# A change to a kernel

A Trainium2 kernel in raw Bass for eight cores. Each change is traced through the code before it is run; then its result is given, and at the end why.

## The inputs

From the reference program:

~~~python
kernel_name = 'mk_hybrid_d1_jaxref_1024_caf3f5'
~~~

The reference program's inputs, by name, type and shape, before any split over the cores:

~~~text
L0_attn_a_x: float32 [8, 4096, 1024]
L0_attn_a_proj_q: float32 [8, 1024, 128]
L0_attn_a_proj_k: float32 [1024, 128]
L0_attn_a_proj_v: float32 [1024, 128]
L0_attn_a_proj_o: float32 [8, 1024, 128]
L0_attn_b_Wk: float32 [1024, 1024]
L0_attn_b_bk: float32 [1024]
L0_attn_b_Wv: float32 [1024, 1024]
L0_attn_b_bv: float32 [1024]
L0_attn_b_ln_g: float32 [1024]
L0_attn_b_ln_b: float32 [1024]
L0_attn_b_Wo: float32 [1024, 1024]
L0_attn_b_bo: float32 [1024]
L0_ffn_w_gate: int32 [3072, 1024]
L0_ffn_w_up: int32 [3072, 1024]
L0_ffn_w_down: int32 [1024, 3072]
~~~

## The kernel

This version passes the check below. Parts that the changes do not touch are left out, as marked.

~~~python
import numpy as np
from contextlib import ExitStack
import concourse.bass as bass
import concourse.mybir as mybir
from concourse.bass_utils import run_bass_kernel_spmd
F32 = mybir.dt.float32
BF16 = mybir.dt.bfloat16
I32 = mybir.dt.int32
AF = mybir.ActivationFunctionType
ALU = mybir.AluOpType
AX = mybir.AxisListType
S, D, HID, NH, DK = 4096, 1024, 3072, 8, 128
NT = S // 128
NQ = 8
# ... lines 15 to 31 left out
DVE_T = []
BATCH = ([(j, 1) for j in range(8)], [(j, 1) for j in range(8, 11)] + [(j, i) for j in range(11, 16) for i in range(2)])
SQ_AT = 8
NPA = len(POOL_T) - 1
# ... lines 36 to 41 stand in the diff
class Slots:
    def __init__(self, sems):
        self.sems, self.n, self.at = sems, [0] * len(sems), {}
    def count(self, key, i):
        self.n[i] += 16
        self.at[key] = (self.sems[i], self.n[i])
        return self.sems[i]
    def wait(self, E, key):
        E.wait_ge(*self.at[key])
def build():
    nc = bass.Bass("TRN2", target_bir_lowering=False, dynamic_dma_scratch_size=16384)
    dx0 = nc.dram_tensor("x0", [S, D], F32, kind="ExternalInput")
# ... lines 54 to 57 left out
    dWk = nc.dram_tensor("Wk", [128, 8 * D], F32, kind="ExternalInput")
    dbk = nc.dram_tensor("bk", [1, D], F32, kind="ExternalInput")
    dWv = nc.dram_tensor("Wv", [128, 8 * D], F32, kind="ExternalInput")
# ... lines 61 to 63 left out
    dWo = nc.dram_tensor("Wo", [128, 8 * D], F32, kind="ExternalInput")
    dbo = nc.dram_tensor("bo", [1, D], F32, kind="ExternalInput")
    dwgu = nc.dram_tensor("wgu", [128, 48 * 1024], I32, kind="ExternalInput")
    dwd = nc.dram_tensor("wd", [128, 24 * 1024], I32, kind="ExternalInput")
    dy = nc.dram_tensor("y", [S, D], F32, kind="ExternalOutput")
    dx1 = nc.dram_tensor("x1s", [S, D], F32)
    dx2 = nc.dram_tensor("x2s", [S, D], F32)
    dx3 = nc.dram_tensor("x3s", [S, D], F32)
    dwgu16 = nc.dram_tensor("wgu16", [128, 48 * 1024], BF16)
    dwd16 = nc.dram_tensor("wd16", [128, 24 * 1024], BF16)
    with ExitStack() as g:
        T = lambda *a: g.enter_context(nc.sbuf_tensor(*a))
# ... lines 76 to 81 stand in the diff
        big = T("big", [128, 8 * S], BF16)
        wr = [big[:, i * 2048:(i + 1) * 2048] for i in range(NWR)]
        lnT, xnT, hact = big[:, 12288:16384], big[:, 16384:20480], big[:, 20480:32768]
        x1v = [big[:, 20480 + i * 2048:22528 + i * 2048].bitcast(F32) for i in range(4)]
        gb = [T(f"gb{i}", [128, 512], BF16) for i in range(2)]
        bns = [T(f"bns{i}", [128, 12], F32) for i in range(2)]
        mvB, rstdB, nmrB = T("mvB", [128, 2 * NT], F32), T("rstdB", [128, NT], F32), T("nmrB", [128, NT], F32)
# ... lines 89 to 95 stand in the diff
        mvB_ok, rstdB_ok, nmrB_ok = sem("b_mvB"), sem("b_rstdB"), sem("b_nmB")
        gu_ok = sem("b_gu")
        silu_ok = sem("b_silu")
        h_ok = sem("b_h")
        pos_ok = sem("a_pos")
        resa_ok = sem("a_res")
        def wload(E, m):
            i = m % 36
            src = dwgu16[:, i * 2048:(i + 1) * 2048] if i < 24 else dwd16[:, (i - 24) * 2048:(i - 23) * 2048]
            E.dma_start(wr[m % NWR], src).then_inc(wl.count(m, m % NWR), 16)
# ... lines 106 to 109 left out
        def gate_up_chunk(E, k, m):
            wl.wait(E, m)
            for o in (0, 1024):
                for c in range(8):
                    i = E.matmul(ps[k % 2][:, o // 2:o // 2 + 512], wr[m % NWR][:, o + c * 128:o + c * 128 + 128],
                                 lnT[:, c * 512:(c + 1) * 512], start=(c == 0), stop=(c == 7))
            i.then_inc(gu_ok, 1)
        cast = Slots([sem("w_cast0"), sem("w_cast1")])
        NCAST = 18
        def stage_a():
            with ExitStack() as aw:
                TA = lambda *a: aw.enter_context(nc.sbuf_tensor(*a))
                xT = big
                K_fm = TA("K_fm", [128, S], BF16)
                Vt = TA("Vt", [128, NT * 128], BF16)
                pq_sb = TA("pq_sb", [128, NH * 1024], BF16)
                pk_sb = TA("pk_sb", [128, 1024], BF16)
                pv_sb = TA("pv_sb", [128, 1024], BF16)
                poT = TA("poT", [128, NH * 1024], BF16)
                Q_all = [TA(f"Q_all{i}", [128, NH * 512], BF16) for i in range(2)]
                O_st = [TA(f"O_st{i}", [128, NH * 512], BF16) for i in range(2)]
                NPT, NXB = 11, 6
                xb = [TA(f"xa{i}", [128, D], F32) for i in range(NXB)]
                xn = [TA(f"xna{i}", [128, D], BF16) for i in range(3)]
                bns = [TA(f"bnsa{i}", [128, 12], F32) for i in range(2)]
                mv = TA("mva", [128, 2 * NT], F32)
                rstd = TA("rstda", [128, NT], F32)
                nmr = TA("nmra", [128, NT], F32)
                PT = [TA(f"PT{i}", [128, 1024], BF16) for i in range(NPT - 3)] + [pk_sb, pv_sb, xn[2]]
                accp = [xb[4][:, 0:512], xb[4][:, 512:1024]]
                accd = xb[5][:, 0:512]
                part = [xn[0][:, 0:512], xn[0][:, 512:1024], xn[1][:, 0:512]]
                sq = TA("sq", [128, 512], BF16)
# ... lines 143 to 149 stand in the diff
                mxq = TA("mxq", [128, 1], F32)
                bnd = TA("bnd", [128, 1], F32)
                negc = [TA(f"negc{i}", [128, 1], F32) for i in range(2)]
                psL = ps[0:2]
                psO = [ps[2][:, 0:512], ps[2][:, 512:1024]]
                psS, psF = ps[3][:, 0:512], ps[3][:, 512:1024]
                ylast = [psF, psS, psO[0], psO[1]]
                xq = [pq_sb[:, i * 1024:(i + 1) * 1024] for i in range(4)]
                psT = [psL[1][:, i * 512:(i + 1) * 512].bitcast(BF16) for i in range(2)]
                const_ok = sem("a_const")
                pkv_ok = sem("a_pkv")
                pql = Slots([sem(f"a_pq{i}") for i in range(2)])
                po_ok = sem("a_po")
                xl = Slots([sem(f"a_xl{i}") for i in range(NXB)])
                xs = Slots([sem(f"a_xs{i}") for i in range(NXB)])
# ... lines 165 to 172 left out
                ap_ok = sem("a_ap")
# ... lines 174 to 200 left out
                res_ok = resa_ok
                CONSTS = 6
                def xt_out(t):
                    return bass.AP(xT, t * 128, [[8 * S, 128], [S, 8], [1, 128]])
                def sync(E):
                    def xload(t):
                        if t >= NXB:
                            E.wait_ge(ap_ok, t - NXB + 1)
                        E.dma_start(xb[t % NXB][:, :], dx0[t * 128:(t + 1) * 128, :]).then_inc(
                            xl.count(("n", t), t % NXB), 16)
# ... lines 211 to 214 left out
                    for b in range(NQ):
                        for tt in range(4):
                            t = 4 * b + tt
                            if t < 4:
                                E.wait_ge(ap_ok, NT)
                            else:
                                xs.wait(E, t - 4)
                            E.dma_start(xb[tt][:, :], dx0[t * 128:(t + 1) * 128, :]).then_inc(
                                xl.count(("r", t), tt), 16)
                        if b == NQ - 2:
                            E.wait_ge(qps_ok, NQ * NH)
                            for i in range(4):
                                xs.wait(E, i)
                                E.dma_start(x1v[i], dx1[i * 128:(i + 1) * 128, :]).then_inc(x1l.count(i, i), 16)
                        for tt in range(4):
                            t = 4 * b + tt
# ... lines 231 to 242 stand in the diff
                    E.dma_start(pv_sb[:, :], dpv[:, :]).then_inc(pkv_ok, 16)
                    E.memset(ones2d[:, :], 1.0).then_inc(const_ok, 1)
                    E.memset(triu[:, :], 0.0).then_inc(const_ok, 1)
                    E.memset(ident[:, :], 1.0).then_inc(const_ok, 1)
                    E.wait_ge(const_ok, 4)
                    E.affine_select(out=ident[:, :], in_=ident[:, :], compare_op=ALU.is_equal, fill=0.0,
# ... lines 249 to 260 left out
                    def qsquare(n, blocks=NQ):
# ... lines 262 to 269 left out
                    for u in range(3, SLOTS):
# ... lines 271 to 275 left out
                        if u < 11:
                            E.wait_ge(ap_ok, 2 * u - 2)
                            if u >= 5:
                                pql.wait(E, u - 5)
                            h = slice((u - 3) * 1024, (u - 2) * 1024)
                            E.dma_start(pq_sb[:, h], dpq[:, h]).then_inc(pql.count(u - 3, u % 2), 16)
                    E.dma_start(poT[:, :], dpo[:, :]).then_inc(po_ok, 16)
                    def castw(n):
                        src, dst, i = (dwgu, dwgu16, n) if n < 12 else (dwd, dwd16, n - 12)
                        if n >= 2:
                            cast.wait(E, n - 2)
                        E.dma_start(dst[:, i * 4096:(i + 1) * 4096],
                                    src[:, i * 4096:(i + 1) * 4096]).then_inc(cast.count(n, n % 2), 16)
# ... lines 289 to 299 left out
                    E.wait_ge(ap_ok, NT)
                    for n in range(NQ * NH):
# ... lines 302 to 307 left out
                        if n == NQ * NH - NH:
                            E.wait_ge(qps_ok, NQ * NH)
                            cast.wait(E, NCAST - 2)
                            cast.wait(E, NCAST - 1)
                        if NQ * NH - NH <= n < NQ * NH - NH + NWR:
                            wload(E, n - (NQ * NH - NH))
                def vector(E):
                    def stats(t):
                        xl.wait(E, ("n", t))
# ... lines 317 to 327 left out
                    def knorm(b):
                        E.wait_ge(kn_ps, b + 1)
                        E.tensor_reduce(kmax[:, b:b + 1], psF[:, :], AX.X, ALU.max).then_inc(kn_ok, 1)
# ... lines 331 to 340 left out
                    def bound_sq(b):
# ... lines 342 to 344 left out
                        E.wait_ge(kn_ok, NQ + 1)
# ... lines 346 to 398 left out
                    def scale(n, i):
# ... lines 400 to 407 left out
                    def yout(n, ps):
                        t, ds = n // 2, n % 2
                        if ds == 0:
                            xl.wait(E, ("r", t))
                        E.wait_ge(y_ok, n + 1)
                        xh = xb[t % 4][:, ds * 512:ds * 512 + 512]
                        E.tensor_tensor(xh, ps, xh, ALU.add).then_inc(res_ok, 1)
                    E.wait_ge(pos_ok, 1)
                    E.tensor_copy(rpos[:, :], posi[:, :]).then_inc(pos_ok, 1)
                    for u in range(SLOTS):
# ... lines 418 to 422 left out
                        if 1 <= u <= 16:
                            E.wait_ge(tr_ok, 2 * u)
                            E.tensor_copy(xt_out(2 * u - 1), psT[1]).then_inc(xTd_ok, 1)
                        for h in QHEADS.get(u - 1, ()):
# ... lines 427 to 429 left out
                    E.wait_ge(kn_ok, NQ)
# ... lines 431 to 433 left out
                    E.wait_ge(ap_ok, NT)
                    for n in range(NQ * NH):
                        b, h = n // NH, n % NH
                        if n >= NH + 1:
                            yout(n - NH - 1, psF[:, :])
                        if n:
                            sums(n - 1)
                            scale(n - 1, 0)
                            scale(n - 1, 1)
                        if b + 1 < NQ:
                            qout(n + NH, psF)
# ... lines 445 to 450 stand in the diff
                            qnorm(n + NH, psF)
                        if h == NH - 1 and b + 1 < NQ:
                            bound_sq(b + 1)
                        for i in range(max(1, len(DVE_T) - 1), len(DVE_T) + 1 if DVE_T else 0):
                            dadd(n, i)
                        if h == NH - 1 and b + 1 < NQ:
                            bound(b + 1)
                        split(n)
                        if n in (NQ * NH - 7, NQ * NH - 6):
                            for t in range(2 * (n - NQ * NH + 7), 2 * (n - NQ * NH + 8)):
                                x1l.wait(E, t)
# ... lines 462 to 468 left out
                        if n == NQ * NH - 4:
# ... lines 470 to 472 left out
                    yout(NQ * NH - NH - 1, psF[:, :])
                    n = NQ * NH - 1
                    sums(n)
                    product(E, 0)
                    for i in range(4):
                        scale(n, i)
# ... lines 479 to 482 left out
                def scalar(E):
                    E.wait_ge(pos_ok, 2)
                    E.activation(rpos[:, :], rpos[:, :], AF.Ln, bias=0.0, scale=1.0).then_inc(pos_ok, 1)
                    E.wait_ge(pos_ok, 3)
                    E.activation(rpos[:, :], rpos[:, :], AF.Exp, bias=0.0, scale=-0.5).then_inc(pos_ok, 1)
                    E.wait_ge(const_ok, 1)
                    def kout(b):
                        E.wait_ge(kps_ok, b + 1)
                        E.activation(K_fm[:, b * 512:(b + 1) * 512], psL[0][:, 0:512], AF.Identity,
                                     bias=0.0, scale=1.0).then_inc(k_ok, 1)
                    def vout(b):
                        E.wait_ge(vps_ok, b + 1)
                        E.activation(Vt[:, b * 512:(b + 1) * 512], psL[0][:, 512:1024], AF.Identity,
                                     bias=0.0, scale=1.0).then_inc(v_ok, 1)
                    def qout(h):
                        E.wait_ge(qps_ok, h + 1)
                        E.activation(Q_all[0][:, h * 512:(h + 1) * 512], psO[h % 2][:, :], AF.Identity,
                                     bias=0.0, scale=1.0).then_inc(q_ok, 1)
                    def apply(t):
# ... lines 502 to 504 left out
                        E.activation(xn[t % 3][:, :], xb[t % NXB][:, :], AF.Identity, bias=nmr[:, t:t + 1],
                                     scale=rstd[:, t:t + 1]).then_inc(ap_ok, 1)
                    def istd(u):
                        E.wait_ge(mv_ok, 2 * u + 2)
                        E.activation(rstd[:, 2 * u:2 * u + 2], mv[:, 4 * u + 1:4 * u + 4:2], AF.Ln, bias=ceps[:, :],
                                     scale=1.0).then_inc(lnx_ok, 1)
                        E.wait_ge(lnx_ok, u + 1)
                        E.activation(rstd[:, 2 * u:2 * u + 2], rstd[:, 2 * u:2 * u + 2], AF.Exp, bias=0.0,
                                     scale=-0.5).then_inc(rstd_ok, 1)
                    for u in range(SLOTS):
# ... lines 515 to 519 left out
                        if 1 <= u <= 16:
                            E.wait_ge(tr_ok, 2 * u - 1)
                            E.activation(xt_out(2 * u - 2), psT[0], AF.Identity, bias=0.0, scale=1.0).then_inc(xTa_ok, 1)
# ... lines 523 to 528 left out
                    def root(b):
                        E.wait_ge(csq_ok, b + 1)
                        E.activation(bnd[:, :], bnd[:, :], AF.Ln, bias=0.0, scale=1.0).then_inc(cln_ok, 1)
                        E.wait_ge(cln_ok, b + 1)
                        E.activation(bnd[:, :], bnd[:, :], AF.Exp, bias=0.0, scale=0.5).then_inc(crt_ok, 1)
                    root(0)
                    for b in range(NQ):
                        E.wait_ge(negc_ok, b + 1)
                        for e in range(128 * b, 128 * b + 128):
# ... lines 538 to 549 left out
                            E.activation(PT[e % NPT][:, :], psL[e % 2][:, :], AF.Exp, bias=negc[b % 2][:, :],
                                         scale=1.0).then_inc(exp_ok, 1)
                            if e == 16 * (NQ * NH - 5) + 8:
                                E.wait_ge(mvB_ok, 4)
                                E.activation(rstdB[:, 0:4], mvB[:, 1:8:2], AF.Ln, bias=ceps[:, :],
                                             scale=1.0).then_inc(lnx0_ok, 1)
                                E.wait_ge(lnx0_ok, 1)
                                E.activation(rstdB[:, 0:4], rstdB[:, 0:4], AF.Exp, bias=0.0,
                                             scale=-0.5).then_inc(rstdB_ok, 1)
                            if e // 16 == NQ * NH - 3 and e % 4 == 1:
                                i = e % 16 // 4
                                E.wait_ge(nmrB_ok, 1)
                                E.activation(xq[i], x1v[i], AF.Identity, bias=nmrB[:, i:i + 1],
                                             scale=rstdB[:, i:i + 1]).then_inc(ap0_ok, 1)
                def tensor(E):
# ... lines 565 to 575 left out
                    def knorm(b):
                        E.wait_ge(ksq_ok, b + 1)
                        E.wait_ge(kn_ok, b)
                        E.matmul(psF[:, :], ones2d[:, :], sq[:, :], start=True, stop=True).then_inc(kn_ps, 1)
                    def turn(t):
                        E.wait_ge(ap_ok, t + 1)
                        if t >= 2:
                            E.wait_ge(xTd_ok if t % 2 else xTa_ok, t // 2)
                        for c in range(8):
                            i = E.transpose(psT[t % 2][:, c * 128:(c + 1) * 128], xn[t % 3][:, c * 128:(c + 1) * 128],
                                            ident[:, :])
                        i.then_inc(tr_ok, 1)
# ... lines 588 to 611 left out
                    for u in range(1, SLOTS):
# ... lines 613 to 632 left out
                        for h in QHEADS.get(u, ()):
                            pql.wait(E, h)
# ... lines 635 to 637 left out
                    E.wait_ge(k_ok, NQ)
                    E.wait_ge(v_ok, NQ)
# ... lines 640 to 681 left out
                    def yproj(n, ps, hs):
                        b, nsub, ds = n // 8, n % 8 // 2, n % 2
                        for h in hs:
                            i = E.matmul(ps, O_st[b % 2][:, h * 512 + nsub * 128:h * 512 + nsub * 128 + 128],
                                         poT[:, h * 1024 + ds * 512:h * 1024 + ds * 512 + 512],
# ... lines 687 to 691 left out
                    E.wait_ge(kn_ok, NQ)
                    qk(0)
                    qk(1)
                    for e in range(1024):
# ... lines 696 to 699 left out
                        if j in QSTEP and n + NH < NQ * NH:
                            if j == 1 and n > NH:
                                E.wait_ge(res_ok, n - NH)
                            elif j == 1 and n:
                                E.wait_ge(qn_ok, n + NH)
                            qproj(n + NH, psF, QSTEP[j])
# ... lines 706 to 712 stand in the diff
                                E.wait_ge(o_ok, 4 * NH * (n // NH))
                                if n + NH < NQ * NH:
                                    E.wait_ge(qn_ok, n + NH + 1)
                                else:
                                    E.wait_ge(res_ok, n - NH)
                            yproj(n - NH, psF[:, :], YSTEP[j])
                        if j == 0 and n:
                            batch(n - 1, 1)
                        if j == 8:
# ... lines 722 to 729 stand in the diff
                        gate_up_chunk(E, k, k)
                    E.wait_ge(o_ok, 4 * NQ * NH)
                    for g in range(8):
                        n = NQ * NH - NH + g
                        if g == 0:
                            E.wait_ge(res_ok, n)
                        if g >= 4:
                            E.wait_ge(res_ok, n - 3)
                        yproj(n, ylast[g % 4], range(NH))
                def stored(E):
                    E.wait_ge(res_ok, 2 * NT)
                    for t in range(NT - 4, NT):
                        xs.wait(E, t)
                return sync, gpsimd, vector, scalar, tensor, stored
        def stage_bcd(stored):
            with ExitStack() as bw:
                TB = lambda *a: bw.enter_context(nc.sbuf_tensor(*a))
                NP, NX, NXN = 16, 5, 4
# ... lines 748 to 752 left out
                xn = [TB(f"xn{i}", [128, D], BF16) for i in range(NXN)]
                zT = TB("zT", [128, 4096], BF16)
# ... lines 755 to 759 left out
                mv = {"B": mvB, **{s: TB(f"mv{s}", [128, 2 * NT], F32) for s in "1r2"}}
                rstd = {"B": rstdB, **{s: TB(f"rstd{s}", [128, NT], F32) for s in "1r2"}}
                nmr = {"B": nmrB, **{s: TB(f"nmr{s}", [128, NT], F32) for s in "1r2"}}
# ... lines 763 to 765 left out
                bkp = TB("bkp", [128, 1024], BF16)
                bvp = TB("bvp", [128, 1024], BF16)
                bias = TB("bias", [128, 1024], BF16)
                gcol = TB("gcol", [128, 8], F32)
# ... lines 770 to 781 stand in the diff
                pos2_ok = sem("b_pos2")
                dn_ok = sem("b_dn")
                y_ok = sem("b_y")
                res_ok = sem("b_res")
                bn_ok = sem("b_bn")
                mv_ok = {"B": mvB_ok, **{s: sem(f"b_mv{s}") for s in "1r2"}}
                lnx_ok = sem("b_lnx")
                rstd_ok = {"B": rstdB_ok, **{s: sem(f"b_rstd{s}") for s in "1r2"}}
                nmr_ok = {"B": nmrB_ok, **{s: sem(f"b_nm{s}") for s in "1r2"}}
                r1p_ok = sem("b_r1p")
                ap_ok = sem("b_ap")
                bias_ps = sem("b_biasps")
                bias_ok = sem("b_bias")
                gs_ok = sem("b_gs")
                kv_ps = sem("b_kvps")
# ... lines 797 to 802 left out
                mem_ok = sem("b_mem")
                cu_ok = sem("b_cu")
                vs_ok = sem("b_vs")
                rs_ok = sem("b_rsp")
                pj_ok = sem("b_pj")
                ts_ok = sem("b_ts")
                x3_ok = sem("b_x3")
                def fronts(p):
                    return 6 <= p <= 13
                def mids(p):
                    return 7 <= p <= 14
                def norm_block(p):
                    return p - 6 if 7 <= p <= 13 else None
                xn_at, xb_at = {}, {}
# ... lines 817 to 827 left out
                xb_key = list(xb_at)
                def xbuf(s, t):
                    return xb[xb_at[s, t] % NX]
                def tcols(dst, t):
                    if dst is zT:
                        return bass.AP(zT, t % 4 * 128, [[4096, 128], [512, 8], [1, 128]])
                    return bass.AP(big, (12288 if dst is lnT else 16384) + t % 4 * 128,
                                   [[8 * S, 128], [512, 8], [1, 128]])
                def plane(buf, comp):
                    return bass.AP(buf, comp * 256, [[4096, 128], [1024, 4], [1, 256]])
                def flat(buf):
                    return bass.AP(buf, 0, [[1024, 128], [256, 4], [1, 256]])
                def rows(t):
                    return slice(t % NT * 128, t % NT * 128 + 128)
                def sync(E):
                    def xload(s, t):
                        n = xb_at[s, t]
                        if n >= NX:
                            s0, t0 = xb_key[n - NX]
                            if s0 == "e":
                                xs.wait(E, t0)
                                E.wait_ge(ap_ok, xn_at["2", t0] + 1)
                            else:
                                E.wait_ge(ap_ok, xn_at[s0, t0] + 1)
                        if s == "1":
                            rs.wait(E, (t // 4, 0, t % 4))
# ... lines 854 to 864 stand in the diff
                            rs.wait(E, (p - (ds == 0), 1 - ds, i))
                        if p >= 8 and ds == 0:
                            xs.wait(E, t - NT)
                        E.dma_start(xr[i][:, :], (dx1 if p < 8 else dx3)[rows(t), ds * 512:ds * 512 + 512]).then_inc(
                            rl.count((p, ds, i), i), 16)
                    def rstore(p, ds, i):
                        E.wait_ge(res_ok, 8 * p + 4 * ds + i + 1)
                        E.dma_start((dx2 if p < 8 else dy)[rows(4 * p + i), ds * 512:ds * 512 + 512],
                                    xr[i][:, :]).then_inc(rs.count((p, ds, i), i), 16)
                    stored(E)
                    for p in range(NP):
# ... lines 876 to 903 stand in the diff
                            rload(p, 1, i)
                        if p == 5:
# ... lines 906 to 918 stand in the diff
                        rs.wait(E, (NP - 1, 1, i))
                def gpsimd(E):
                    stored(E)
                    E.memset(onesq[:, :], 1.0).then_inc(one_ok, 1)
                    for m in range(NWR, 36 * NP):
                        p, i = (m - NWR) // 36, (m - NWR) % 36
                        if i < 24:
                            E.wait_ge(gu_ok, 24 * p + i + 1)
                        elif i % 6 == 5:
# ... lines 928 to 931 left out
                        if m == 36:
                            for dst, src in ((bcol, dlnb), (gcol, dlng)):
                                E.dma_start(dst[:, :], src[:, :]).then_inc(cwo_ok, 16)
                            for dst, src in ((bkp, dbk), (bvp, dbv), (carry, dbo)):
                                E.dma_start(dst[:, :], bass.AP(src, 0, [[0, 128], [1, 1024]])).then_inc(cwo_ok, 16)
                        if m % 5 == 0 and 40 <= m < 160:
                            j = (m - 40) // 5
                            dst, src = ((Wgo, dWo), (Wk, dWk), (Wv, dWv))[j // 8]
                            c = slice(j % 8 * 1024, j % 8 * 1024 + 1024)
                            E.dma_start(dst[:, c], src[:, c]).then_inc(cwo_ok if j < 8 else cwk_ok, 16)
                def vector(E):
# ... lines 943 to 951 left out
                    def xstats(s, t):
                        xl.wait(E, (s, t))
                        stats(s, t, xbuf(s, t))
                    def negmean(s, t, n, count):
                        E.wait_ge(mv_ok[s], t + n)
                        E.wait_ge(rstd_ok[s], count)
                        E.scalar_tensor_tensor(nmr[s][:, t:t + n], mv[s][:, 2 * t:2 * t + 2 * n:2], -1.0,
                                               rstd[s][:, t:t + n], ALU.mult, ALU.mult).then_inc(nmr_ok[s], 1)
                    def residual(p, ds, i):
                        rl.wait(E, (p, ds, i))
                        E.wait_ge(y_ok, 8 * p + 4 * ds + i + 1)
                        E.scalar_tensor_tensor(xr[i][:, :], psY[i][:, :], S127, xr[i][:, :],
                                               ALU.mult, ALU.add).then_inc(res_ok, 1)
# ... lines 965 to 978 left out
                    def bound(b, i):
                        if i == 0:
                            E.wait_ge(kn_ok, 4 * b + 4)
                        if i == 12 and b:
                            E.wait_ge(ap_ok, xn_at["r", 4 * b - 1] + 1)
                        quat(QUAT_BOUND, i, 2 * b, vals, bb)
                    def retrieve(b, i):
                        if i == 0:
                            E.wait_ge(mem_ok, 4 * b + 4)
                        quat(QUAT_RETR, i, 2 * b + 1, vals, bb)
                    def keyval(t):
# ... lines 990 to 992 left out
                        for j, (dst, brow) in enumerate(((keys, bkp), (vals, bvp))):
                            E.wait_ge(kv_ps, 2 * t + j + 1)
# ... lines 995 to 1013 left out
                    def remember(t):
                        E.wait_ge(mem_ps, t + 1)
                        if t:
                            E.wait_ge(cu_ok, t)
                        E.tensor_tensor(vals[:, t % 4 * 1024:t % 4 * 1024 + 1024], psX[0][:, :], carry[:, :],
                                        ALU.add).then_inc(mem_ok, 1)
                        E.wait_ge(mem_ok, t + 1)
                        E.tensor_tensor(carry[:, :], psX[1][:, :], carry[:, :], ALU.add).then_inc(cu_ok, 1)
# ... lines 1022 to 1030 left out
                    def base(t):
                        xt = xbuf("e", t)
                        xl.wait(E, ("e", t))
# ... lines 1034 to 1036 left out
                    def rest(t):
                        xt = xbuf("e", t)
                        E.wait_ge(ts_ok, t + 1)
                        E.wait_ge(pj_ok, t + 1)
# ... lines 1041 to 1044 left out
                        i.then_inc(x3_ok, 1)
                        E.wait_ge(x3_ok, t + 1)
# ... lines 1047 to 1053 left out
                    for p in range(NP):
# ... lines 1055 to 1089 left out
                        if p == 3:
                            E.wait_ge(cwo_ok, 16 * 13)
                            E.tensor_copy(bass.AP(sc[0], 0, [[1024, 128], [128, 8], [1, 128]]),
                                          bass.AP(bcol, 0, [[8, 128], [1, 8], [0, 128]])).then_inc(bias_ok, 1)
# ... lines 1094 to 1100 left out
                        if p == 3:
                            for ds in range(2):
                                h = slice(ds * 512, ds * 512 + 512)
                                E.wait_ge(bias_ps, ds + 1)
                                E.tensor_tensor(bias[:, h], psX[0][:, h], carry[:, h], ALU.add).then_inc(bias_ok, 1)
                            E.wait_ge(bias_ok, 3)
                            E.memset(carry[:, :], 0.0).then_inc(bias_ok, 1)
                            E.wait_ge(bias_ok, 4)
# ... lines 1109 to 1117 left out
                        if fronts(p):
# ... lines 1119 to 1124 left out
                        if fronts(p):
                            for i in range(NB0 - 4, NB0):
                                bound(p - 6, i)
                def scalar(E):
                    nl = 0
                    def root(s, t, n):
# ... lines 1131 to 1136 left out
                        E.activation(r, mv[s][:, 2 * t + 1:2 * t + 2 * n:2], AF.Ln, bias=ceps[:, :],
                                     scale=1.0).then_inc(lnx_ok, 1)
                        nl += 1
                        E.wait_ge(lnx_ok, nl)
                        E.activation(r, r, AF.Exp, bias=0.0, scale=-0.5).then_inc(rstd_ok[s], 1)
                    def apply(s, t, src, count):
# ... lines 1143 to 1157 stand in the diff
                            k = 24 * p + hc
                            E.wait_ge(gu_ok, k + 1)
                            if k >= 2:
                                E.wait_ge(h_ok, k - 1)
                            E.activation(gb[k % 2][:, :], ps[k % 2][:, 0:512], AF.Silu, bias=0.0,
                                         scale=S127).then_inc(silu_ok, 1)
# ... lines 1164 to 1169 left out
                            if mids(p) and norm_block(p):
                                f = norm_block(p)
                                if hc == HM + 8:
                                    root("1", 4 * f, 4)
                                if HM + 10 <= hc < HM + 14:
# ... lines 1175 to 1182 stand in the diff
                                E.activation(Wgo[:, c * 1024:(c + 1) * 1024], Wgo[:, c * 1024:(c + 1) * 1024],
                                             AF.Identity, bias=0.0, scale=gcol[:, c:c + 1]).then_inc(gs_ok, 1)
                        if mids(p):
                            root("r", 4 * b, 4)
# ... lines 1187 to 1197 stand in the diff
                            E.activation(rn[:, :], rn[:, :], AF.Ln, bias=0.0, scale=1.0).then_inc(nrl, 1)
                            E.wait_ge(nrl, 2 * f + 1)
                            E.activation(rn[:, :], rn[:, :], AF.Exp, bias=0.0, scale=-0.5).then_inc(nrl, 1)
                def tensor(E):
                    def gate_up(p, hc):
                        k = 24 * p + hc
                        if hc < 2:
                            E.wait_ge(res_ok, 8 * p - 2 + 2 * hc)
# ... lines 1206 to 1211 stand in the diff
                            wl.wait(E, m)
                            if ds == 0 and g == 5:
                                E.wait_ge(h_ok, 24 * p + 24)
                            for nsub in range(4):
                                if g == 0 and ds == 0:
# ... lines 1217 to 1220 left out
                                elif g == 0:
                                    E.wait_ge(res_ok, 8 * p + nsub + 1)
# ... lines 1223 to 1225 left out
                                                 hact[:, hc * 512 + nsub * 128:hc * 512 + nsub * 128 + 128],
                                                 wr[m % NWR][:, j * 512:(j + 1) * 512],
                                                 start=(hc == 0), stop=(hc == 23), skip_group_check=True)
                                if g == 5:
# ... lines 1230 to 1238 stand in the diff
                            E.wait_ge(kv_ok, 8 * (t // 4 + 2) - 1 + t % 4)
                        for ds in range(2):
                            h = slice(ds * 512, ds * 512 + 512)
                            for c in range(8):
                                i = E.matmul(pt[:, h], zT[:, c * 512 + t % 4 * 128:c * 512 + t % 4 * 128 + 128],
                                             Wgo[:, c * 1024 + ds * 512:c * 1024 + ds * 512 + 512],
# ... lines 1245 to 1251 stand in the diff
                            for ds in range(2):
                                h = slice(ds * 512, ds * 512 + 512)
                                for c in range(8):
                                    i = E.matmul(psX[j][:, h],
                                                 xnT[:, c * 512 + t % 4 * 128:c * 512 + t % 4 * 128 + 128],
                                                 w[:, c * 1024 + ds * 512:c * 1024 + ds * 512 + 512],
                                                 start=(c == 0), stop=(c == 7))
                            i.then_inc(kv_ps, 1)
# ... lines 1260 to 1269 stand in the diff
                                             start=True, stop=True, skip_group_check=True)
                        m.then_inc(mem_ps, 1)
                    for p in range(NP):
                        b = p - 7
                        if p == 7:
                            E.wait_ge(one_ok, 1)
                        for hc in range(24):
                            if p or hc >= 3:
# ... lines 1278 to 1286 stand in the diff
                                                 Wgo[:, c * 1024 + ds * 512:c * 1024 + ds * 512 + 512],
                                                 start=(c == 0), stop=(c == 7), skip_group_check=True)
                                i.then_inc(bias_ps, 1)
                        if p == 6:
                            E.wait_ge(bias_ok, 4)
                            E.wait_ge(gs_ok, 8)
                            E.wait_ge(cwk_ok, 16 * 16)
# ... lines 1294 to 1299 stand in the diff
                            for t in range(4 * b, 4 * b + 4):
# ... lines 1301 to 1308 stand in the diff
        def sync(E):
            sync_a(E)
            sync_b(E)
# ... lines 1312 to 1362 left out
~~~

## The check

Each version is built for the chip and then run in the instruction-level simulator with its race detector on. The run must end, and the outputs must be finite and agree with the reference within bounds. A version can fail by a data race, a semaphore race, a deadlock, NaN or inf, wrong values, a read of memory that it has not written, or a refusal by the build. The simulator fills memory that was never written with NaN and refuses most reads of bytes that still belong to an earlier tile.

## Change 1, to the kernel above

~~~diff
--- before.py
+++ after.py
@@ -36,6 +36,7 @@
 NDA = len(DVE_T) + 4
 SLOTS = 19
 QHEADS = {u: (u - 7,) for u in range(7, 15)}
+TURN0 = {62: (0, 1), 63: (2, 3)}
 NB0 = 10
 HM = 6
 RETR = {4: (0, 2), 5: (2, 4), 6: (4, 6), 7: (6, 8), 8: (8, 12), 9: (12, 16), 10: (16, 20), 11: (20, 24), 12: (24, 28)}
@@ -76,6 +77,7 @@
         sem = lambda name: g.enter_context(nc.semaphore(name))
         ceps = T("ceps", [128, 1], F32)
         triu = T("triu", [128, 128], BF16)
+        ident = T("ident", [128, 128], BF16)
         rpos = T("rpos", [128, NT], F32)
         posi = T("posi", [128, NT], I32)
         NWR = 6
@@ -89,7 +91,8 @@
         ps = [g.enter_context(nc.psum_tensor(f"ps{i}", [128, 1024], F32)) for i in range(4)]
         wl = Slots([sem(f"b_w{i}") for i in range(NWR)])
         x1l = Slots([sem(f"s_xl{i}") for i in range(4)])
-        tl0 = Slots([sem(f"s_tr{i}") for i in range(4)])
+        tp0_ok = sem("s_tp")
+        tv0_ok = sem("s_tv")
         bn0_ok = sem("s_bn")
         lnx0_ok = sem("s_lnx")
         ap0_ok = sem("s_ap")
@@ -143,7 +146,6 @@
                 tot = TA("tot", [32, 512], F32)
                 rec = TA("rec", [32, 512], F32)
                 ones2d = TA("ones2d", [128, 128], BF16)
-                ident = TA("ident", [128, 128], BF16)
                 kmax = TA("kmax", [128, NQ], F32)
                 mxk = TA("mxk", [128, 1], F32)
                 qmax = TA("qmax", [128, NH], F32)
@@ -231,12 +233,6 @@
                             E.wait_ge(res_ok, 2 * t + 2)
                             E.dma_start(dx1[t * 128:(t + 1) * 128, :], xb[tt][:, :]).then_inc(
                                 xs.count(t, tt), 16)
-                            if b == NQ - 2 and tt == 2:
-                                for i in range(4):
-                                    E.wait_ge(ap0_ok, i + 1)
-                                    E.dma_start_transpose(
-                                        out=bass.AP(big, 12288 + i * 128, [[8 * S, 128], [512, 8], [1, 128]]),
-                                        in_=xq[i]).then_inc(tl0.count(i, i), 16)
                 def gpsimd(E):
                     E.memset(ceps[:, :], EPS).then_inc(const_ok, 1)
                     E.dma_start(pk_sb[:, :], dpk[:, :]).then_inc(pkv_ok, 16)
@@ -445,6 +441,10 @@
                         if n:
                             scale(n - 1, 2)
                             scale(n - 1, 3)
+                        for i in TURN0.get(n, ()):
+                            E.wait_ge(tp0_ok, i + 1)
+                            E.tensor_copy(bass.AP(big, 12288 + i * 128, [[8 * S, 128], [512, 8], [1, 128]]),
+                                          psF.bitcast(BF16)).then_inc(tv0_ok, 1)
                         for i in range(1, len(DVE_T) - 1):
                             dadd(n, i)
                         if b + 1 < NQ:
@@ -706,7 +706,19 @@
                         if j == 10 and n + NH < NQ * NH:
                             E.wait_ge(q_ok, n + NH + 1)
                             qnorm(n + NH, psF)
+                        if j in (8, 10) and n in TURN0:
+                            i = TURN0[n][j // 10]
+                            E.wait_ge(ap0_ok, i + 1)
+                            E.wait_ge(res_ok, n - NH)
+                            if i:
+                                E.wait_ge(tv0_ok, i)
+                            for c in range(8):
+                                m = E.transpose(psF.bitcast(BF16)[:, c * 128:(c + 1) * 128],
+                                                xq[i][:, c * 128:(c + 1) * 128], ident[:, :])
+                            m.then_inc(tp0_ok, 1)
                         if j in YSTEP and n >= NH:
+                            if j == 12 and n in TURN0:
+                                E.wait_ge(tv0_ok, TURN0[n][1] + 1)
                             if j == 12:
                                 if n == NH:
                                     E.wait_ge(po_ok, 16)
@@ -722,8 +734,7 @@
                             batch(n, 0)
                     batch(NQ * NH - 1, 1)
                     E.wait_ge(exp_ok, 1024)
-                    for i in range(4):
-                        tl0.wait(E, i)
+                    E.wait_ge(tv0_ok, 4)
                     for k in range(3):
                         if k == 2:
                             E.wait_ge(h_ok, 1)
@@ -770,12 +781,14 @@
                 bcol = TB("bcol", [128, 8], BF16)
                 onesq = TB("onesq", [128, 128], BF16)
                 psX = ps[2:4]
+                psT = [p[:, 0:512].bitcast(BF16) for p in psX]
                 psY = [ps[i // 2][:, i % 2 * 512:i % 2 * 512 + 512] for i in range(4)]
                 xl = Slots([sem(f"b_xl{i}") for i in range(NX)])
                 xs = Slots([sem(f"b_xs{i}") for i in range(NX)])
                 rl = Slots([sem(f"b_rl{i}") for i in range(4)])
                 rs = Slots([sem(f"b_rs{i}") for i in range(4)])
-                tl = Slots([sem(f"b_tr{i}") for i in range(NXN)])
+                tp_ok = sem("b_tp")
+                tv_ok = sem("b_tv")
                 cwo_ok = sem("b_cwo")
                 cwk_ok = sem("b_cwk")
                 one_ok = sem("b_one")
@@ -854,11 +867,6 @@
                             rs.wait(E, (t // 4, 1, t % 4))
                         src = dx1 if s == "B" else dx2
                         E.dma_start(xbuf(s, t)[:, :], src[rows(t), :]).then_inc(xl.count((s, t), n % NX), 16)
-                    def turn(s, t, dst):
-                        n = xn_at[s, t]
-                        E.wait_ge(ap_ok, n + 1)
-                        E.dma_start_transpose(out=tcols(dst, t), in_=xn[n % NXN][:, :]).then_inc(
-                            tl.count((s, t), n % NXN), 16)
                     def rload(p, ds, i):
                         t = 4 * p + i
                         if p or ds:
@@ -876,28 +884,14 @@
                         for i in range(4):
                             if p < 7:
                                 xload("B", 4 * (p + 1) + i)
-                                if p == 6:
-                                    turn("1", i, xnT)
                             elif norm_block(p):
                                 xload("1", 4 * norm_block(p) + i)
                         for i in range(4):
                             rload(p, 0, i)
-                        if p < 7:
-                            E.wait_ge(gu_ok, 24 * p + 24)
-                            for i in range(4):
-                                turn("B", 4 * (p + 1) + i, lnT)
                         if mids(p):
                             b = p - 7
                             for i in range(4):
-                                if fronts(p):
-                                    if i == 0:
-                                        E.wait_ge(kv_ps, 8 * (p - 6))
-                                    turn("1", 4 * (p - 6) + i, xnT)
                                 xload("e", 4 * b + i)
-                            if b:
-                                E.wait_ge(pj_ok, 4 * b)
-                            for i in range(4):
-                                turn("r", 4 * b + i, zT)
                         for i in range(4):
                             rstore(p, 0, i)
                         for i in range(4):
@@ -906,13 +900,11 @@
                             for i in range(4):
                                 xload("1", i)
                         if mids(p):
-                            E.wait_ge(gu_ok, 24 * p + 24)
                             for i in range(4):
                                 t = 4 * (p - 7) + i
                                 E.wait_ge(x3_ok, t + 1)
                                 E.dma_start(dx3[rows(t), :], xbuf("e", t)[:, :]).then_inc(
                                     xs.count(t, xb_at["e", t] % NX), 16)
-                                turn("2", t, lnT)
                         for i in range(4):
                             rstore(p, 1, i)
                     for i in range(4):
@@ -1143,15 +1135,18 @@
                         n = xn_at[s, t]
                         E.wait_ge(nmr_ok[s], count)
                         if n >= NXN:
-                            tl.wait(E, xn_key[n - NXN])
+                            E.wait_ge(tp_ok, n - NXN + 1)
                         E.activation(xn[n % NXN][:, :], src, AF.Identity, bias=nmr[s][:, t:t + 1],
                                      scale=rstd[s][:, t:t + 1]).then_inc(ap_ok, 1)
+                    def turned(s, t, dst):
+                        n = xn_at[s, t]
+                        E.wait_ge(tp_ok, n + 1)
+                        E.activation(tcols(dst, t), psT[n % 2], AF.Identity, bias=0.0, scale=1.0).then_inc(tv_ok, 1)
                     def normal(s, t, count):
                         root(s, t, 4)
                         E.wait_ge(rstd_ok[s], count)
                         for i in range(4):
                             apply(s, t + i, xbuf(s, t + i)[:, :], count)
-                    xn_key = list(xn_at)
                     for p in range(NP):
                         b = p - 7
                         for hc in range(24):
@@ -1175,8 +1170,12 @@
                                     t = 4 * f + hc - HM - 10
                                     E.wait_ge(rstd_ok["1"], f + 1)
                                     apply("1", t, xbuf("1", t)[:, :], f + 1)
+                            if fronts(p) and 19 <= hc < 23:
+                                turned("1", 4 * (p - 6) + hc - 19, xnT)
                         if p < 7:
                             normal("B", 4 * (p + 1), p + 2)
+                            for i in range(4):
+                                turned("B", 4 * (p + 1) + i, lnT)
                         if p == 3:
                             E.wait_ge(bias_ps, 2)
                             for c in range(8):
@@ -1187,11 +1186,16 @@
                             E.wait_ge(rstd_ok["r"], b + 1)
                             for t in range(4 * b, 4 * b + 4):
                                 apply("r", t, bb[:, t % 4 * 1024:t % 4 * 1024 + 1024], b + 1)
+                            for t in range(4 * b, 4 * b + 4):
+                                turned("r", t, zT)
                         if mids(p):
                             for t in range(4 * b, 4 * b + 4):
                                 root("2", t, 1)
                                 E.wait_ge(rstd_ok["2"], t + 1)
                                 apply("2", t, xbuf("e", t)[:, :], t + 1)
+                                if t % 4 >= 2:
+                                    for e in range(2):
+                                        turned("2", 4 * b + 2 * (t % 4 - 2) + e, lnT)
                         if fronts(p):
                             f = p - 6
                             E.wait_ge(nrm, 8 * f + 8)
@@ -1206,6 +1210,29 @@
                         else:
                             E.wait_ge(h_ok, k - 1)
                         gate_up_chunk(E, k, 36 * p + hc)
+                    def turn(s, t):
+                        n = xn_at[s, t]
+                        E.wait_ge(ap_ok, n + 1)
+                        if n >= 2:
+                            E.wait_ge(tv_ok, n - 1)
+                        for c in range(8):
+                            i = E.transpose(psT[n % 2][:, c * 128:(c + 1) * 128], xn[n % NXN][:, c * 128:(c + 1) * 128],
+                                            ident[:, :])
+                        i.then_inc(tp_ok, 1)
+                    def turns(p, ds, g):
+                        if ds == 0 and g in (1, 2):
+                            if p == 4 and g == 1:
+                                E.wait_ge(bias_ok, 3)
+                            for i in (2 * g - 2, 2 * g - 1):
+                                if p < 7:
+                                    turn("B", 4 * (p + 1) + i)
+                                elif mids(p):
+                                    turn("r", 4 * (p - 7) + i)
+                        if ds == 1 and mids(p) and g < 3:
+                            if g == 0:
+                                E.wait_ge(x3_ok, 4 * (p - 6))
+                            for i in ((0, 1), (2,), (3,))[g]:
+                                turn("2", 4 * (p - 7) + i)
                     def down(p, ds):
                         for g in range(6):
                             m = 36 * p + 24 + 6 * ds + g
@@ -1230,9 +1257,10 @@
                                     i.then_inc(y_ok, 1)
                             if g < 5:
                                 i.then_inc(dn_ok, 1)
+                            turns(p, ds, g)
                     def project(t):
                         pt = psX[t % 2]
-                        tl.wait(E, ("r", t))
+                        E.wait_ge(tv_ok, xn_at["r", t] + 1)
                         if t % 4 >= 2:
                             E.wait_ge(x3_ok, t - 1)
                         elif t // 4 < 7:
@@ -1245,7 +1273,7 @@
                                              start=(c == 0), stop=(c == 7))
                         i.then_inc(pj_ok, 1)
                     def keyval(t):
-                        tl.wait(E, ("1", t))
+                        E.wait_ge(tv_ok, xn_at["1", t] + 1)
                         for j, w in enumerate((Wk, Wv)):
                             if t % 4:
                                 E.wait_ge(kv_ok, 2 * t - 1 + j)
@@ -1260,10 +1288,12 @@
                     def running(t):
                         b, i = t // 4, t % 4
                         if i:
-                            E.wait_ge(cu_ok, t)
+                            E.wait_ge(mem_ok, t)
                         else:
                             E.wait_ge(qs, 28 * (2 * b + 1))
                         for j, w in enumerate((triu, onesq)):
+                            if i and j:
+                                E.wait_ge(cu_ok, t)
                             for ds in range(2):
                                 m = E.matmul(psX[j][:, ds * 512:ds * 512 + 512], w[:, :],
                                              bb[:, i * 1024 + ds * 512:i * 1024 + ds * 512 + 512],
@@ -1278,9 +1308,14 @@
                                 gate_up(p, hc)
                             if mids(p) and HM <= hc < HM + 4:
                                 running(4 * b + hc - HM)
+                            if fronts(p) and 18 <= hc < 22:
+                                if hc == 18 and mids(p):
+                                    E.wait_ge(cu_ok, 4 * b + 4)
+                                turn("1", 4 * (p - 6) + hc - 18)
                         down(p, 0)
                         if p == 3:
                             E.wait_ge(bias_ok, 1)
+                            E.wait_ge(tv_ok, xn_at["B", 19] + 1)
                             for ds in range(2):
                                 for c in range(8):
                                     i = E.matmul(psX[0][:, ds * 512:ds * 512 + 512], sc[0][:, c * 128:(c + 1) * 128],
@@ -1294,6 +1329,7 @@
                         if mids(p):
                             E.wait_ge(cu_ok, 4 * b + 4)
                         if fronts(p):
+                            E.wait_ge(tv_ok, (xn_at["r", 4 * b + 3] if mids(p) else xn_at["B", 31]) + 1)
                             for t in range(4 * (p - 6), 4 * (p - 5)):
                                 keyval(t)
                         if mids(p):
@@ -1301,8 +1337,7 @@
                                 project(t)
                         down(p, 1)
                         if p < 15:
-                            for i in range(4):
-                                tl.wait(E, ("B", 4 * (p + 1) + i) if p < 7 else ("2", 4 * b + i))
+                            E.wait_ge(tv_ok, xn_at[("B", 4 * p + 7) if p < 7 else ("2", 4 * b + 3)] + 1)
                 return sync, gpsimd, vector, scalar, tensor
         sync_a, pool_a, vector_a, scalar_a, tensor_a, stored = stage_a()
         sync_b, pool_b, vector_b, scalar_b, tensor_b = stage_bcd(stored)
~~~

### Trace

1. Hunks in order.
   - `TURN0 = {62: (0, 1), 63: (2, 3)}` is new. `ident` moves from stage A's `TA` to the outer `T` (256 bytes per partition now live in stage BCD).
   - `tl0` becomes `tp0_ok`, `tv0_ok`. Four sync DMA transposes go; the vector engine gains copies from `psF` (bank 7) into `lnT`; tensor gains transposes at j = 8 and 10.
   - Stage BCD: `psT` is banks 4 and 6, the lower halves of `psX`. `tl` becomes `tp_ok`, `tv_ok`.
   - Sync loses `turn` and its `gu_ok`, `kv_ps`, `pj_ok` waits.
   - Scalar gains `turned`; tensor gains `turn` and `turns`, inside `down` and at hc 18..21.
   - `project`, `keyval`, `running`, the p = 3 bias and the end of each p get new waits.

2. Operands. `psF.bitcast(BF16)` is [128, 1024] BF16, 2048 bytes, one bank. Each transpose writes 128 contiguous columns, even in count and 4-byte aligned. The Trainium skill's PSUM page says such a transpose puts each element in its place, and lets VectorE and ScalarE read PSUM in any dtype. The destination pattern [512, 8],[1, 128] at 12288 + i*128 ends at 16384, inside `lnT`. Legal.

3. Stage A, n = 62. Does a transpose overwrite a live `psF`? `E.wait_ge(res_ok, n - NH)` is 54, which `yout(53)` sets; that is the yout at the top of vector's step 62. qproj and qnorm stopped at n = 55. At j = 10, i = 1, the wait `tv0_ok` >= 1 covers the copy of i = 0. At j = 12 the wait is `tv0_ok` >= 2, before `yproj(54)`. At n = 63 the numbers are 55, then 2 and 3, then 4. Bank 7 is ordered.

4. Can this deadlock? Tensor at (62, 10) needs vector's first copy, after `sums(61)` and `scale(61, 0..3)`. The earlier steps' `E.wait_ge(q_ok, n + NH + 1)` at j = 10 already needed sums and the first two scales, so those do not need later tensor work. The body of `scale` is left out, so the last two rest on the shared product. `ap0_ok` reaches 4 in scalar's step 61. `split(n)` follows the copies, but exp up to j = 10 reuses only PT slots of step n - 1 (NPT = 11). No cycle appears.

5. Does the `lnT` copy overwrite live `xT`? The last qproj is at n = 55 on TensorE; the skill's TensorE page says matmuls complete in program order, so `tp0_ok` follows those reads. The tail `E.wait_ge(tv0_ok, 4)` precedes the gate/up chunks. Closed.

6. B blocks, p = 0..6. `turn` for n waits `ap_ok` n+1 and `tv_ok` n-1, so the same-parity bank is drained. Scalar applies all four, then runs four `turned`; tensor issues two at g = 1 and two at g = 2. `lnT` reads by gate_up are earlier on TensorE, so the lost `gu_ok` wait is replaced by `tp_ok`. At p = 3 the bias matmul waits for B 19. At p = 4, `bias_ok` >= 3 covers both reads of `psX[0]`. The end of p waits for B 4p+7, the block's last tile. Closed.

7. "1" blocks, middle trip p = 8, b = 1. `running` uses both psX at hc 6..9. Before the turn at hc 18, `E.wait_ge(cu_ok, 4 * b + 4)` is 8, vector's last read. Scalar applies at hc 16..19; turns are at hc 18..21, drains at hc 19..22. Turn 2 at hc 20 needs the drain of turn 0 at scalar's hc 19, which needs only gate_up(19). No cycle. For p = 6 the apply is in left-out lines.

8. `running` split: `psX[0]` waits `mem_ok` >= t, its reader's count; `psX[1]` waits `cu_ok` >= t. Both readers of t-1 are covered. For i = 0, the previous p ended with a wait on the last `turned`. Closed.

9. "r" then "2" at p = 8. r turns come in `down(p, 0)`. Before keyval, `E.wait_ge(tv_ok, (xn_at["r", 4 * b + 3] ...) + 1)` drains all four. project's first two tiles then wait `kv_ok`. In `down(p, 1)`, `x3_ok` >= 4b+4 is met before the "2" turns. Scalar at t%4 = 2 drains "2" tiles 0 and 1, turned at g = 0; `x3_ok` for the fourth tile does not need that drain in the printed lines. Closed for this trip.

10. Last middle pass, p = 14, b = 7. `fronts(14)` is false (6 <= p <= 13), `mids(14)` is true. The wait of step 9 stands under `if fronts(p):`, so it does not run here. What drains r 30 and r 31 before `project(28)`?
   - `turns(14, 0, 2)` issues r 30 and r 31; r 31 waits `tv_ok` >= n31 - 1, that is r 29 drained.
   - `project(28)` waits `E.wait_ge(tv_ok, xn_at["r", t] + 1)`: r 28 drained only. Since t%4 = 0, the `x3_ok` branch is skipped; since t//4 = 7, the `kv_ok` branch is skipped too.
   - It then writes `pt = psX[0]`, columns 0..511, which is bank 4 = `psT[0]`.
   - The r tiles have consecutive n, so exactly one of r 30 and r 31 has even n and lies in `psT[0]`. Scalar's `turned` reads it in `E.activation(tcols(dst, t), psT[n % 2], ...)`.

11. Could another wait order them? Between the turns at g = 2 and the project are g = 3..5 with `wl`, and `h_ok` 24p+24 at g = 5, then `cu_ok` 4b+4 = 32. `h_ok` and `cu_ok` come from work that precedes these drains; weight loads depend on `gu_ok` and on the down progress. Scalar's next signals after the drains, root("2"), themselves depend on the project. So no printed wait orders scalar's read of that r tile with TensorE's write to bank 4. Three down groups give time for the drain, so the values may well be right, but time is not order. The PSUM page asks for a semaphore guard per bank × quadrant.

12. Remaining points. At p = 14 the r turns also lack an explicit `cu_ok` wait; `ap_ok` for "r" follows vector's retrieve, which follows `remember` in vector's FIFO. `zT` and `xnT` overwrites follow earlier TensorE reads through `tp_ok`. xn slot reuse waits `tp_ok` >= n-3. At p = 15 there are no turns. `ident` grows stage BCD by 256 bytes only, with the same initialisation.

13. Weighing: p = 0..13 close, on the `tv_ok` wait before keyval among others. At p = 14 that wait is skipped and `project(28)` can overwrite a transpose result that scalar has not been shown to have read. A detector judging by ordering meets it on every schedule. The forecast is a data race on PSUM bank 4; the remaining doubt is whether the wide time gap hides it.

Verdict before the run: it fails with a data race (chance of passing: 17 in 100).

### Result

The version failed with a data race.

~~~text
PsumBankConflict: PSUM bank conflict (core 0): PE WRITE(ps2) and the earlier Activation READ(ps2) both use PSUM bank 4, partitions 0-31, and nothing orders them: the earlier instruction is Activation instruction #1877 and engine PE is only synchronized with Activation instructions through #1876.
Prior Instruction I-17757 : ACT Activation out=[dt.bfloat16@zT_set+256:[[4096, 128], [512, 8], [1, 128]]] in=[dt.bfloat16@ps2_set:[[2048, 128], [1, 1024]], 0, 1, 0] func=ActivationFunctionType.Identity  update:S[b_tv]++1
Current Instruction I-40586 :  PE Matmult out=[dt.float32@ps2_set:[[1024, 128], [1, 512]]] in=[dt.bfloat16@Wgo_sb_set:[[8192, 128], [1, 512]], dt.bfloat16@zT_set:[[4096, 128], [1, 128]]] start_tensor_calc=True stop_tensor_calc=False tile_size=(128, 128) tile_position=(0, 0) 
~~~

## Trying a fix

Step 10 found this: PE's `project(28)` write to ps2, bank 4, meets the unordered `turned` read of r 30 (`zT_set+256`). #1876 matches r 29. The skipped drain wait must also run when only `mids(p)` holds; r 31 and `project(29)` in bank 6 need it too.

~~~diff
--- before.py
+++ after.py
@@ -1329,6 +1329,7 @@
                         if mids(p):
                             E.wait_ge(cu_ok, 4 * b + 4)
+                        if fronts(p) or mids(p):
+                            E.wait_ge(tv_ok, (xn_at["r", 4 * b + 3] if mids(p) else xn_at["B", 31]) + 1)
                         if fronts(p):
-                            E.wait_ge(tv_ok, (xn_at["r", 4 * b + 3] if mids(p) else xn_at["B", 31]) + 1)
                             for t in range(4 * (p - 6), 4 * (p - 5)):
                                 keyval(t)
~~~

At p = 14 tensor now waits until all four r tiles are drained, so both banks are free before `project(28)` and `project(29)`. Scalar reaches those drains with turns already issued in `down(14, 0)`, so no cycle arises; passes 7 to 13 already use this wait. What follows at p = 14, the "2" turns and `down(14, 1)`, repeats earlier passes. The remaining risk is a hidden fault late in p = 14 or p = 15. Chance of passing: 90 in 100.

The patched version passed the check.

The run confirms that moving the drain wait under `if fronts(p) or mids(p):` ends the report and that no other fault shows at p = 14 or 15 in the simulator; the patched version was not run on a chip. It cures the fault and keeps the change whole. It gives up one small overlap: `project(28)`, which writes `psX[0]`, now also waits for r 31's drain of bank 6, which nothing before `project(29)` needs.

## Why change 1 failed

The rule is the Trainium skill's PSUM page: two engines on one bank × quadrant at once collide, with an error and wrong data, so the guard goes by bank. Before the change the r tiles were turned by DMA from `xn` into `zT` and used no PSUM, so of the r tiles `project` had to wait for its own alone. On a chip the results would be harmed if the accesses overlapped or the write came first; three down groups lie between, so that may be rare.

The trace in hindsight. The forecast was right, and steps 10 and 11 decided it and hold. Of the two tiles that step 10 left open, the message's `zT` offset 256, which is t % 4 = 2, settles on r 30. The doubt in step 13, whether the time gap hides the fault, is settled: the detector reports it. Step 4 rested on the left-out body of `scale`, step 7 on left-out lines for p = 6, and step 12 on vector lines that are not printed; the patched version's pass supports them in the simulator.

To carry over. When PE transposes take over PSUM banks that matmuls also use, check for every pass of the loop, the last included, that some wait orders the final drain before the next matmul into those banks, and that it does not stand only under a condition narrower than the one that issues the transposes.
